# Reworked start-up table staging, split broadcast of the ids, an earlier place for one-hot building and a later one for the fourth dot round in a DLRM tower kernel

A Trainium2 kernel in raw Bass, reviewed for correctness before it was run.

## The reference

~~~python
import numpy as np
import jax
import jax.numpy as jnp
def _softmax(x, axis=-1):
    return jax.nn.softmax(x, axis=axis)
def _gelu(x):
    return jax.nn.gelu(x, approximate=True)
def _silu(x):
    return jax.nn.silu(x)
def _sigmoid(x):
    return jax.nn.sigmoid(x)
def _layernorm(x, axis=-1, eps=1e-05):
    m = jnp.mean(x, axis=axis, keepdims=True)
    v = jnp.var(x, axis=axis, keepdims=True)
    return (x - m) / jnp.sqrt(v + eps)
def _scatter_add(tgt, idx, src, axis=0):
    return tgt.at[idx].add(src)
def _segment_sum(src, seg, n):
    return jax.ops.segment_sum(src, seg, n)
kernel_name = 'mk_dlrm_tower_d1_rec_r8_bbb537'
def setup_inputs(seed: int=0):
    np.random.seed(seed)
    _w = jnp.asarray
    def _rec_inputs():
        import jax
        import jax.numpy as jnp
        _tk = jax.random.key(seed)
        dense_ctx = jax.random.normal(jax.random.fold_in(_tk, 190), (2048, 16), jnp.float32)
        ids = jnp.stack([jax.random.randint(jax.random.fold_in(_tk, 200 + f), (2048,), 0, v, jnp.int32) for f, v in enumerate([1000, 12500, 125000, 1250, 1000, 1250, 1000, 1250, 1250, 12500, 12500, 12500, 1000, 12500, 1250, 12500, 12500, 1000, 1000, 1250, 12500, 1250, 1250, 1250, 1000, 1250, 1000])], axis=1)
        tbl_0 = 0.05 * jax.random.normal(jax.random.fold_in(_tk, 500 + 0), (1000, 128), jnp.float32)
        tbl_1 = 0.05 * jax.random.normal(jax.random.fold_in(_tk, 500 + 1), (12500, 128), jnp.float32)
        tbl_2 = 0.05 * jax.random.normal(jax.random.fold_in(_tk, 500 + 2), (125000, 128), jnp.float32)
        tbl_3 = 0.05 * jax.random.normal(jax.random.fold_in(_tk, 500 + 3), (1250, 128), jnp.float32)
        tbl_4 = 0.05 * jax.random.normal(jax.random.fold_in(_tk, 500 + 4), (1000, 128), jnp.float32)
        tbl_5 = 0.05 * jax.random.normal(jax.random.fold_in(_tk, 500 + 5), (1250, 128), jnp.float32)
        tbl_6 = 0.05 * jax.random.normal(jax.random.fold_in(_tk, 500 + 6), (1000, 128), jnp.float32)
        tbl_7 = 0.05 * jax.random.normal(jax.random.fold_in(_tk, 500 + 7), (1250, 128), jnp.float32)
        tbl_8 = 0.05 * jax.random.normal(jax.random.fold_in(_tk, 500 + 8), (1250, 128), jnp.float32)
        tbl_9 = 0.05 * jax.random.normal(jax.random.fold_in(_tk, 500 + 9), (12500, 128), jnp.float32)
        tbl_10 = 0.05 * jax.random.normal(jax.random.fold_in(_tk, 500 + 10), (12500, 128), jnp.float32)
        tbl_11 = 0.05 * jax.random.normal(jax.random.fold_in(_tk, 500 + 11), (12500, 128), jnp.float32)
        tbl_12 = 0.05 * jax.random.normal(jax.random.fold_in(_tk, 500 + 12), (1000, 128), jnp.float32)
        tbl_13 = 0.05 * jax.random.normal(jax.random.fold_in(_tk, 500 + 13), (12500, 128), jnp.float32)
        tbl_14 = 0.05 * jax.random.normal(jax.random.fold_in(_tk, 500 + 14), (1250, 128), jnp.float32)
        tbl_15 = 0.05 * jax.random.normal(jax.random.fold_in(_tk, 500 + 15), (12500, 128), jnp.float32)
        tbl_16 = 0.05 * jax.random.normal(jax.random.fold_in(_tk, 500 + 16), (12500, 128), jnp.float32)
        tbl_17 = 0.05 * jax.random.normal(jax.random.fold_in(_tk, 500 + 17), (1000, 128), jnp.float32)
        tbl_18 = 0.05 * jax.random.normal(jax.random.fold_in(_tk, 500 + 18), (1000, 128), jnp.float32)
        tbl_19 = 0.05 * jax.random.normal(jax.random.fold_in(_tk, 500 + 19), (1250, 128), jnp.float32)
        tbl_20 = 0.05 * jax.random.normal(jax.random.fold_in(_tk, 500 + 20), (12500, 128), jnp.float32)
        tbl_21 = 0.05 * jax.random.normal(jax.random.fold_in(_tk, 500 + 21), (1250, 128), jnp.float32)
        tbl_22 = 0.05 * jax.random.normal(jax.random.fold_in(_tk, 500 + 22), (1250, 128), jnp.float32)
        tbl_23 = 0.05 * jax.random.normal(jax.random.fold_in(_tk, 500 + 23), (1250, 128), jnp.float32)
        tbl_24 = 0.05 * jax.random.normal(jax.random.fold_in(_tk, 500 + 24), (1000, 128), jnp.float32)
        tbl_25 = 0.05 * jax.random.normal(jax.random.fold_in(_tk, 500 + 25), (1250, 128), jnp.float32)
        tbl_26 = 0.05 * jax.random.normal(jax.random.fold_in(_tk, 500 + 26), (1000, 128), jnp.float32)
        _rk = jax.random.fold_in(_tk, 7)
        W_top1 = 0.0521996 * jax.random.normal(jax.random.fold_in(_tk, 801), (367, 512), jnp.float32)
        W_top2 = 0.0441942 * jax.random.normal(jax.random.fold_in(_tk, 802), (512, 256), jnp.float32)
        W_top3 = 0.0625 * jax.random.normal(jax.random.fold_in(_tk, 803), (256, 1), jnp.float32)
        b_top1 = jnp.zeros((512,), jnp.float32)
        b_top2 = jnp.zeros((256,), jnp.float32)
        return (dense_ctx, ids, tbl_0, tbl_1, tbl_2, tbl_3, tbl_4, tbl_5, tbl_6, tbl_7, tbl_8, tbl_9, tbl_10, tbl_11, tbl_12, tbl_13, tbl_14, tbl_15, tbl_16, tbl_17, tbl_18, tbl_19, tbl_20, tbl_21, tbl_22, tbl_23, tbl_24, tbl_25, tbl_26, W_top1, b_top1, W_top2, b_top2, W_top3)
    dense_ctx, ids, tbl_0, tbl_1, tbl_2, tbl_3, tbl_4, tbl_5, tbl_6, tbl_7, tbl_8, tbl_9, tbl_10, tbl_11, tbl_12, tbl_13, tbl_14, tbl_15, tbl_16, tbl_17, tbl_18, tbl_19, tbl_20, tbl_21, tbl_22, tbl_23, tbl_24, tbl_25, tbl_26, W_top1, b_top1, W_top2, b_top2, W_top3 = _rec_inputs()
    def _L0_rec_setup():
        import jax, jax.numpy as jnp
        import numpy as np
        def _tri_indices(num_feas):
            return np.array([i * num_feas + j for j in range(1, num_feas) for i in range(j)], dtype=np.int32)
        key = jax.random.key(seed)
        batch, num_feas, embed_dim = (2048, 27, 128)
        inputs = jax.random.normal(key, (batch, num_feas, embed_dim), dtype=jnp.float32)
        return {'inputs': inputs, 'num_feas': num_feas}
    _L0_rec_all = _L0_rec_setup()
    _L0_rec_in = {k: v for k, v in _L0_rec_all.items() if k in ()}
    del _L0_rec_all
    return {'dense_ctx': dense_ctx, 'ids': ids, 'tbl_0': tbl_0, 'tbl_1': tbl_1, 'tbl_2': tbl_2, 'tbl_3': tbl_3, 'tbl_4': tbl_4, 'tbl_5': tbl_5, 'tbl_6': tbl_6, 'tbl_7': tbl_7, 'tbl_8': tbl_8, 'tbl_9': tbl_9, 'tbl_10': tbl_10, 'tbl_11': tbl_11, 'tbl_12': tbl_12, 'tbl_13': tbl_13, 'tbl_14': tbl_14, 'tbl_15': tbl_15, 'tbl_16': tbl_16, 'tbl_17': tbl_17, 'tbl_18': tbl_18, 'tbl_19': tbl_19, 'tbl_20': tbl_20, 'tbl_21': tbl_21, 'tbl_22': tbl_22, 'tbl_23': tbl_23, 'tbl_24': tbl_24, 'tbl_25': tbl_25, 'tbl_26': tbl_26, 'W_top1': W_top1, 'b_top1': b_top1, 'W_top2': W_top2, 'b_top2': b_top2, 'W_top3': W_top3}
def reference(dense_ctx, ids, tbl_0, tbl_1, tbl_2, tbl_3, tbl_4, tbl_5, tbl_6, tbl_7, tbl_8, tbl_9, tbl_10, tbl_11, tbl_12, tbl_13, tbl_14, tbl_15, tbl_16, tbl_17, tbl_18, tbl_19, tbl_20, tbl_21, tbl_22, tbl_23, tbl_24, tbl_25, tbl_26, W_top1, b_top1, W_top2, b_top2, W_top3):
    import jax
    import jax.numpy as jnp
    def _L0_rec_ref(inputs, num_feas):
        import jax, jax.numpy as jnp
        import numpy as np
        def _tri_indices(num_feas):
            return np.array([i * num_feas + j for j in range(1, num_feas) for i in range(j)], dtype=np.int32)
        dot = jnp.einsum('bnd,bmd->bnm', inputs, inputs)
        idx = jnp.asarray(_tri_indices(num_feas))
        flat = dot.reshape(inputs.shape[0], num_feas * num_feas)
        return flat[:, idx]
    e = jnp.stack([tbl_0[ids[:, 0]], tbl_1[ids[:, 1]], tbl_2[ids[:, 2]], tbl_3[ids[:, 3]], tbl_4[ids[:, 4]], tbl_5[ids[:, 5]], tbl_6[ids[:, 6]], tbl_7[ids[:, 7]], tbl_8[ids[:, 8]], tbl_9[ids[:, 9]], tbl_10[ids[:, 10]], tbl_11[ids[:, 11]], tbl_12[ids[:, 12]], tbl_13[ids[:, 13]], tbl_14[ids[:, 14]], tbl_15[ids[:, 15]], tbl_16[ids[:, 16]], tbl_17[ids[:, 17]], tbl_18[ids[:, 18]], tbl_19[ids[:, 19]], tbl_20[ids[:, 20]], tbl_21[ids[:, 21]], tbl_22[ids[:, 22]], tbl_23[ids[:, 23]], tbl_24[ids[:, 24]], tbl_25[ids[:, 25]], tbl_26[ids[:, 26]]], axis=1)
    z = _L0_rec_ref(e, 27)
    z = z.reshape(z.shape[0], -1)
    h = jnp.concatenate([z, dense_ctx], axis=1)
    h = jnp.maximum(h @ W_top1 + b_top1, 0.0)
    h = jnp.maximum(h @ W_top2 + b_top2, 0.0)
    y = h @ W_top3
    return y
_drawn_inputs = setup_inputs
def setup_inputs(seed=0):
    import zlib
    import numpy as np
    out = dict(_drawn_inputs(seed))
    spreads = {'b_top1': (0.0, 0.1), 'b_top2': (0.0, 0.1)}
    factors = {}
    for name, (base, spread) in spreads.items():
        noise = np.random.default_rng([zlib.crc32(name.encode()), seed]).standard_normal(out[name].shape)
        drawn = base * np.exp(spread * noise) if base else spread * noise
        out[name] = jnp.asarray(drawn.astype(out[name].dtype))
    for name, factor in factors.items():
        out[name] = (out[name] * factor).astype(out[name].dtype)
    return out
~~~

## The kernel before

This version passed the check below.

~~~python
import concourse.bass as bass
from concourse import mybir
F32 = mybir.dt.float32
F32R = mybir.dt.float32r
F16 = mybir.dt.float16
I32 = mybir.dt.int32
ALU = mybir.AluOpType
ACT = mybir.ActivationFunctionType
P = 128
QUAD = 32
NF = 27
D = 128
BATCH = 2048
TILES = BATCH // P
PAIRS = TILES // 2
CTX = 16
H1, H2 = 512, 256
C1, C2 = H1 // P, H2 // P
SG = 4
RG = 8
ROUNDS = P // (SG * RG)
NJ = NF - 1
JS = 7
PICKED = (17, 18, 26, 24, 0, 12)
NPICK = len(PICKED)
GATHERED = [f for f in range(NF) if f not in PICKED]
VOCAB = 1000
VP = 125
VC = VOCAB // VP
PARTS = 2
NHOT = 3
TG = 4
GROUPS = [GATHERED[n:n + TG] for n in range(0, len(GATHERED), TG)]
NTG = len(GROUPS)
assert len(GROUPS[-1]) + 2 <= TG
FIRST_TILE = [("rows", 0), ("rows", 1), ("rows", 2), ("rows", 3), ("pick", 0), ("pick", 1),
              ("rows", 4), ("pick", 2), ("pick", 3), ("rows", 5), ("pick", 4), ("pick", 5)]
FIRST_OF_ALL = [("pick", 0), ("rows", 0), ("pick", 1), ("rows", 1), ("pick", 2), ("rows", 2),
                ("pick", 3), ("rows", 3), ("rows", 4), ("rows", 5), ("pick", 4), ("pick", 5)]
SECOND_TILE = [("rows", g) for g in range(NTG)]
BANKS = len(FIRST_TILE) + len(SECOND_TILE)
assert BANKS % 2 == 0
assert all(FIRST_OF_ALL.index(x) <= FIRST_TILE.index(x)
           for x in [("rows", NTG - 1)] + [("pick", k) for k in range(NPICK - NHOT, NPICK)])
def runs(features):
    out = []
    for k, f in enumerate(features):
        if out and out[-1][1] + out[-1][2] == f:
            out[-1] = (out[-1][0], out[-1][1], out[-1][2] + 1)
        else:
            out.append((k, f, 1))
    return out
def emb_count(i, h, kind, k):
    first = FIRST_OF_ALL if isinstance(i, int) and i == 0 else FIRST_TILE
    n = len(first) + SECOND_TILE.index((kind, k)) if h else first.index((kind, k))
    return BANKS * i + n + 1
def build(nc, dense_ctx, ids, tables, W1, b1, W2, b2, W3, out):
    ids_tiles = ids.rearrange("(p t) f -> p t f", t=TILES)
    ctx_tiles = dense_ctx.rearrange("(p t) c -> p t c", t=TILES)
    ids_rows = nc.dram_tensor("ids_rows", (NPICK, BATCH), F16, kind="Internal").ap()
    from contextlib import ExitStack
    stack = ExitStack()
    with stack:
        def sb(name, shape, dt=F32):
            return stack.enter_context(nc.sbuf_tensor(name, shape, dt))
        def ps(name, shape):
            return stack.enter_context(nc.psum_tensor(name, shape, F32))
        def sem(name):
            return stack.enter_context(nc.semaphore(name))
        ids_sb = [sb(f"ids_{h}", [P, NF], I32) for h in range(2)]
        ctx_sb = sb("ctx_sb", [P, 2, CTX])
        rows = [sb(f"rows_{h}", [P, len(GATHERED), D]) for h in range(2)]
        embT = sb("embT", [P, 2 * P, QUAD])
        dots = sb("dots", [P, JS, 2 * P])
        w1_sb = sb("w1_sb", [P, JS, H1])
        w2_sb = sb("w2_sb", [P, C1, H2])
        w3_sb = sb("w3_sb", [P, C2])
        b1_sb = sb("b1_sb", [P, C1])
        b2_sb = sb("b2_sb", [P, C2])
        h1_sb = sb("h1_sb", [P, C1, 2 * P])
        h2_sb = sb("h2_sb", [P, C2, 2 * P])
        y_sb = sb("y_sb", [P, TILES])
        ident = sb("ident", [P, P])
        ids_all = sb("ids_all", [P, TILES, NF], I32)
        ids_f32 = sb("ids_f32", [P, NPICK, TILES])
        ids_f16 = sb("ids_f16", [NPICK * TILES, P], F16)
        ids_bc = sb("ids_bc", [P, NPICK, BATCH], F16)
        row_of_i32 = sb("row_of_i32", [P, VC], I32)
        row_of = sb("row_of", [P, VC])
        table_f32 = [sb(f"table_f32_{n}", [P, VC * D]) for n in range(2)]
        parts = sb("parts", [P, NPICK, PARTS, VC * D], F32R)
        hot = sb("hot", [P, NHOT, VC, 2 * P], F32R)
        pE = [ps(f"pE_{n}", [P, TG, P]) for n in range(2)]
        pG = [ps(f"pG_{n}", [P, RG, P]) for n in range(2)]
        pM = [ps(f"pM_{n}", [P, 2, 2 * P]) for n in range(2)]
        pY = pM[0][:, 1, 0:2]
        pI = pM[0][:, 0, 0:P]
        w_loaded = sem("w_loaded")
        ids_all_loaded = sem("ids_all_loaded")
        ids_cast = sem("ids_cast")
        ids_turned = sem("ids_turned")
        ids_f16_made = sem("ids_f16_made")
        ids_rows_stored = sem("ids_rows_stored")
        ids_bc_loaded = sem("ids_bc_loaded")
        row_of_steps = sem("row_of_steps")
        table_loaded = [sem(f"table_loaded_{n}") for n in range(2)]
        part_s = sem("part_s")
        part_v = sem("part_v")
        w1_zeroed = sem("w1_zeroed")
        ident_steps = sem("ident_steps")
        zeroed = sem("zeroed")
        ids_loaded = [sem(f"ids_loaded_{h}") for h in range(2)]
        ctx_loaded = sem("ctx_loaded")
        arrived = [[sem(f"arrived_{h}_{g}") for g in range(NTG)] for h in range(2)]
        rows_free = sem("rows_free")
        tiles_begun = sem("tiles_begun")
        hot_made = sem("hot_made")
        emb_ready = sem("emb_ready")
        emb_copied = sem("emb_copied")
        multiplied = sem("multiplied")
        dots_v = sem("dots_v")
        dots_s = sem("dots_s")
        h1_summed = sem("h1_summed")
        h1_v, h1_s = sem("h1_v"), sem("h1_s")
        h2_summed = sem("h2_summed")
        h2_v, h2_s = sem("h2_v"), sem("h2_s")
        y_summed = sem("y_summed")
        y_copied = sem("y_copied")
        stored = sem("stored")
        W_DMAS = (NF - 1) + 1 + 4
        block = stack.enter_context(nc.Block())
        @block.sync
        def _(sp):
            def load_ids(h, i):
                sp.dma_start(ids_sb[h][:, :], ids_tiles[:, 2 * i + h, :]).then_inc(ids_loaded[h], 16)
            def load_ctx(i):
                sp.dma_start(ctx_sb[:, :, :], ctx_tiles[:, bass.ds(2 * i, 2), :]).then_inc(ctx_loaded, 16)
            def load_table(k):
                sp.dma_start(table_f32[k % 2][0:VP, :], tables[PICKED[k]].rearrange("(p c) d -> p (c d)", c=VC))\
                  .then_inc(table_loaded[k % 2], 16)
            load_ids(0, 0)
            sp.dma_start(ids_all[:, :, :], ids_tiles).then_inc(ids_all_loaded, 16)
            load_table(0)
            load_table(1)
            load_ids(1, 0)
            load_ctx(0)
            sp.wait_ge(ids_f16_made, 1)
            sp.dma_start(ids_rows.rearrange("f (t p) -> (f t) p", p=P), ids_f16[:, :]).then_inc(ids_rows_stored, 16)
            sp.wait_ge(ids_rows_stored, 16)
            sp.dma_start(ids_bc[:, :, :], ids_rows.partition_broadcast(P)).then_inc(ids_bc_loaded, 16)
            for k in range(2, NPICK):
                sp.wait_ge(part_v, k - 1)
                load_table(k)
            sp.wait_ge(w1_zeroed, 1)
            for j in range(1, NF):
                r, s, first = j // JS, j % JS, j * (j - 1) // 2
                sp.dma_start(w1_sb[QUAD * r:QUAD * r + j, s, :], W1[first:first + j, :]).then_inc(w_loaded, 16)
            sp.dma_start(w1_sb[0:CTX, 0, :], W1[NF * (NF - 1) // 2:, :]).then_inc(w_loaded, 16)
            sp.dma_start(w2_sb[:, :, :], W2.rearrange("(c p) n -> p c n", p=P)).then_inc(w_loaded, 16)
            sp.dma_start(w3_sb[:, :], W3.rearrange("(c p) o -> p (c o)", p=P),
                         allow_slow_non_contiguous=True).then_inc(w_loaded, 16)
            sp.dma_start(b1_sb[:, :], b1.rearrange("(c p) -> p c", p=P),
                         allow_slow_non_contiguous=True).then_inc(w_loaded, 16)
            sp.dma_start(b2_sb[:, :], b2.rearrange("(c p) -> p c", p=P),
                         allow_slow_non_contiguous=True).then_inc(w_loaded, 16)
            with sp.Fori(1, PAIRS) as i:
                for h in range(2):
                    sp.wait_ge(emb_ready, emb_count(i - 1, h, "rows", NTG - 1))
                    load_ids(h, i)
                load_ctx(i)
            sp.wait_ge(y_copied, PAIRS + 2)
            sp.dma_start(out.rearrange("(p t) o -> p (t o)", t=TILES), y_sb[:, :]).then_inc(stored, 16)
            sp.wait_ge(stored, 16)
        @block.gpsimd
        def _(pool):
            def gather_pair(i, first):
                for h in range(2):
                    if not first:
                        pool.wait_ge(emb_ready, emb_count(i - 1, h, "rows", NTG - 1))
                        pool.sem_inc(rows_free, 1)
                    pool.wait_ge(ids_loaded[h], 16 * i + 16)
                    pool.sem_inc(tiles_begun, 1)
                    for g in range(NTG):
                        for k, f in enumerate(GROUPS[g]):
                            pool.indirect_dma_start(
                                rows[h][:, TG * g + k, :], None, tables[f],
                                bass.IndirectOffsetOnAxis(ids_sb[h][:, f:f + 1], 0),
                            ).then_inc(arrived[h][g], 16)
            pool.memset(ident[:, :], 0.0).then_inc(ident_steps, 1)
            pool.iota(row_of_i32[:, :], [[1, VC]], base=0, channel_multiplier=VC).then_inc(row_of_steps, 1)
            pool.wait_ge(ident_steps, 1)
            pool.affine_select(out=ident[:, :], in_=ident[:, :], compare_op=ALU.not_equal, fill=1.0,
                               base=0, pattern=[[-1, P]], channel_multiplier=1).then_inc(ident_steps, 1)
            gather_pair(0, True)
            with pool.Fori(1, PAIRS) as i:
                gather_pair(i, False)
        @block.tensor
        def _(pe):
            def bank_free(n, i, first):
                if n >= 2 or not first:
                    pe.wait_ge(emb_copied, BANKS * i + n - 1)
            def transpose_group(h, g, n, i, first=False):
                pe.wait_ge(arrived[h][g], 16 * len(GROUPS[g]) * (i + 1))
                bank_free(n, i, first)
                for k in range(len(GROUPS[g])):
                    last = nc.tensor.transpose(pE[n % 2][:, k, :], rows[h][:, TG * g + k, :], ident[:, :])
                if g == NTG - 1 and h == 1:
                    pe.wait_ge(ctx_loaded, 16 * i + 16)
                    for k in range(2):
                        last = nc.tensor.transpose(pE[n % 2][0:CTX, TG - 2 + k, :], ctx_sb[:, k, :], ident[:, :])
                last.then_inc(emb_ready, 1)
            def pick(k, n, i, first=False):
                if first:
                    pe.wait_ge(part_v, k + 1)
                pe.wait_ge(hot_made, NPICK * i + k + 1)
                bank_free(n, i, first)
                for c in range(VC):
                    for part in range(PARTS):
                        last = nc.tensor.matmul(
                            pE[n % 2][:, 0:2, :].rearrange("p a b -> p (a b)"), parts[0:VP, k, part, D * c:D * c + D],
                            hot[0:VP, k % NHOT, c, :], start=(c + part == 0), stop=(c == VC - 1 and part == PARTS - 1))
                last.then_inc(emb_ready, 1)
            def multiply_round(h, k, i, first=False):
                if k == 0:
                    pe.wait_ge(emb_copied, BANKS * i + (len(FIRST_TILE), BANKS)[h])
                if not (first and k < 2):
                    pe.wait_ge(dots_v, 2 * ROUNDS * i + ROUNDS * h + k - 1)
                    pe.wait_ge(dots_s, 2 * ROUNDS * i + ROUNDS * h + k - 1)
                for n in range(RG):
                    s = P * h + SG * (RG * k + n)
                    last = nc.tensor.matmul(
                        pG[k % 2][:, n, 0:SG * NJ],
                        embT[:, s:s + SG, :].rearrange("p s f -> p (s f)"),
                        embT[:, s:s + SG, 1:NF], start=True, stop=True)
                last.then_inc(multiplied, 1)
            def layer1(n, rounds, at=0, size=2 * P):
                pe.wait_ge(dots_v, rounds)
                pe.wait_ge(dots_s, rounds)
                pe.wait_ge(y_copied, n + 1)
                for c in range(C1):
                    for s in range(JS):
                        last = nc.tensor.matmul(pM[c // 2][:, c % 2, 0:size], w1_sb[:, s, P * c:P * c + P],
                                                dots[:, s, at:at + size], start=(s == 0), stop=(s == JS - 1))
                    if c % 2:
                        last.then_inc(h1_summed, 1)
            def layer2(n, size=2 * P):
                pe.wait_ge(h1_s, 2 * n + 2)
                pe.wait_ge(h1_v, 2 * n + 2)
                for c in range(C2):
                    for k in range(C1):
                        last = nc.tensor.matmul(pM[c][:, 0, 0:size], w2_sb[:, k, P * c:P * c + P], h1_sb[:, k, 0:size],
                                                start=(k == 0), stop=(k == C1 - 1))
                    last.then_inc(h2_summed, 1)
            def layer3(n, size=2 * P):
                pe.wait_ge(h2_s, n + 1)
                pe.wait_ge(h2_v, n + 1)
                for h in range(size // P):
                    for k in range(C2):
                        last = nc.tensor.matmul(pY[:, h:h + 1], h2_sb[:, k, P * h:P * h + P],
                                                w3_sb[:, k:k + 1], start=(k == 0), stop=(k == C2 - 1))
                last.then_inc(y_summed, 1)
            def first_tile(i, first):
                for n, (kind, k) in enumerate(FIRST_OF_ALL if first else FIRST_TILE):
                    if kind == "rows":
                        transpose_group(0, k, n, i, first)
                        if not first and k < ROUNDS:
                            multiply_round(1, k, i - 1)
                    else:
                        pick(k, n, i, first)
            def second_tile(i, first, last):
                for g in range(NTG):
                    transpose_group(1, g, len(FIRST_TILE) + g, i, first)
                    if g == 0 and not first:
                        layer1(i - 1, 2 * ROUNDS * i)
                    if 1 <= g <= ROUNDS:
                        multiply_round(0, g - 1, i, first)
                    if g == 2 and not first:
                        layer2(i - 1)
                    if g == 3 and not first:
                        layer3(i - 1)
                if last:
                    pe.wait_ge(emb_copied, BANKS * (i + 1))
                    layer1(i, 2 * ROUNDS * i + ROUNDS, 0, P)
            pe.wait_ge(ident_steps, 2)
            pe.wait_ge(ids_cast, 1)
            nc.tensor.transpose(pI[0:NPICK * TILES, :], ids_f32[:, :, :].rearrange("p f t -> p (f t)"), ident[:, :])\
                .then_inc(ids_turned, 1)
            first_tile(0, True)
            pe.wait_ge(zeroed, 2)
            second_tile(0, True, False)
            pe.wait_ge(w_loaded, 16 * W_DMAS)
            with pe.Fori(1, PAIRS - 1) as i:
                first_tile(i, False)
                second_tile(i, False, False)
            first_tile(PAIRS - 1, False)
            second_tile(PAIRS - 1, False, True)
            multiply_round(1, 0, PAIRS - 1)
            layer2(PAIRS - 1, P)
            multiply_round(1, 1, PAIRS - 1)
            layer3(PAIRS - 1, P)
            multiply_round(1, 2, PAIRS - 1)
            multiply_round(1, 3, PAIRS - 1)
            layer1(PAIRS, 2 * ROUNDS * PAIRS, P, P)
            layer2(PAIRS, P)
            layer3(PAIRS, P)
        def copy_dots(copy, h, k, quadrants, done):
            for q in quadrants:
                for r in range(4):
                    j0, j1 = max(JS * r, 1), min(JS * r + JS, NF)
                    s0 = P * h + SG * RG * k + q
                    last = copy(
                        dots[QUAD * r:QUAD * r + QUAD, j0 - JS * r:j1 - JS * r, s0:s0 + SG * RG - SG + 1:SG]
                        .rearrange("p j n -> p n j"),
                        pG[k % 2][QUAD * q:QUAD * q + QUAD, :, NJ * q + j0 - 1:NJ * q + j1 - 1])
            last.then_inc(done, 1)
        def copy_embeddings(copy, bank, h, kind, k):
            if kind == "pick":
                f = PICKED[k]
                last = copy(embT[:, :, f], bank[:, 0:2, :].rearrange("p a b -> p (a b)"))
            else:
                if h == 1 and k == NTG - 1:
                    copy(dots[0:CTX, 0, :], bank[0:CTX, TG - 2:TG, :].rearrange("p a b -> p (a b)"))
                for at, f, count in runs(GROUPS[k]):
                    last = copy(embT[:, P * h:P * h + P, f:f + count].rearrange("p s f -> p f s"),
                                bank[:, at:at + count, :])
            last.then_inc(emb_copied, 1)
        @block.vector
        def _(dve):
            def make_hot(k, i, first):
                if k >= NHOT:
                    dve.wait_ge(emb_ready, emb_count(i, 0, "pick", k - NHOT))
                elif not first:
                    dve.wait_ge(emb_ready, emb_count(i - 1, 0, "pick", k + NHOT * ((NPICK - 1 - k) // NHOT)))
                for c in range(VC):
                    last = nc.vector.tensor_scalar(hot[0:VP, k % NHOT, c, :], ids_bc[0:VP, k, bass.ds(2 * P * i, 2 * P)],
                                                   row_of[0:VP, c:c + 1], None, ALU.is_equal)
                last.then_inc(hot_made, 1)
            def copy_round(h, k, i):
                dve.wait_ge(multiplied, 2 * ROUNDS * i + ROUNDS * h + k + 1)
                copy_dots(nc.vector.tensor_copy, h, k, (0, 1), dots_v)
            def relu1(n, size=2 * P):
                dve.wait_ge(h1_summed, 2 * n + 2)
                for c in (2, 3):
                    nc.vector.tensor_scalar(h1_sb[:, c, 0:size], pM[1][:, c % 2, 0:size], b1_sb[:, c:c + 1], 0.0,
                                            ALU.add, ALU.max).then_inc(h1_v, 1)
            def relu2(n, size=2 * P):
                dve.wait_ge(h2_summed, C2 * n + 2)
                nc.vector.tensor_scalar(h2_sb[:, 1, 0:size], pM[1][:, 0, 0:size], b2_sb[:, 1:2], 0.0,
                                        ALU.add, ALU.max).then_inc(h2_v, 1)
            def copy_y(n, at, size=2):
                dve.wait_ge(y_summed, n + 1)
                nc.vector.tensor_copy(y_sb[:, bass.ds(at, size)], pY[:, 0:size]).then_inc(y_copied, 1)
            def first_tile(i):
                for r in range(ROUNDS):
                    copy_round(1, r, i - 1)
                    if r % 2:
                        make_hot(r // 2, i, False)
                for k in range(2, NPICK):
                    make_hot(k, i, False)
            def second_tile(i):
                relu1(i - 1)
                copy_round(0, 0, i)
                copy_round(0, 1, i)
                relu2(i - 1)
                copy_round(0, 2, i)
                copy_y(i - 1, 2 * (i - 1))
                copy_round(0, 3, i)
            dve.wait_ge(ids_all_loaded, 16)
            for k, f in enumerate(PICKED):
                last = nc.vector.tensor_copy(ids_f32[:, k, :], ids_all[:, :, f])
            last.then_inc(ids_cast, 1)
            dve.wait_ge(row_of_steps, 1)
            nc.vector.tensor_copy(row_of[:, :], row_of_i32[:, :]).then_inc(row_of_steps, 1)
            for k in range(NPICK):
                dve.wait_ge(part_s, k + 1)
                nc.vector.tensor_tensor(parts[0:VP, k, 1, :], table_f32[k % 2][0:VP, :], parts[0:VP, k, 0, :],
                                        ALU.subtract).then_inc(part_v, 1)
                if k == 0:
                    dve.wait_ge(row_of_steps, 2)
                    dve.wait_ge(ids_bc_loaded, 16)
                if k < NHOT:
                    make_hot(k, 0, True)
            nc.vector.memset(embT[:, :, NF:QUAD], 0.0).then_inc(zeroed, 1)
            make_hot(NHOT, 0, True)
            nc.vector.memset(dots[:, :, :], 0.0).then_inc(zeroed, 1)
            nc.vector.memset(w1_sb[:, :, :], 0.0).then_inc(w1_zeroed, 1)
            for k in range(NHOT + 1, NPICK):
                make_hot(k, 0, True)
            nc.vector.memset(y_sb[:, :], 0.0).then_inc(y_copied, 1)
            dve.wait_ge(zeroed, 2)
            for r in range(ROUNDS):
                copy_round(0, r, 0)
            dve.wait_ge(w_loaded, 16 * W_DMAS)
            with dve.Fori(1, PAIRS - 1) as i:
                first_tile(i)
                second_tile(i)
            first_tile(PAIRS - 1)
            second_tile(PAIRS - 1)
            relu1(PAIRS - 1, P)
            copy_round(1, 0, PAIRS - 1)
            relu2(PAIRS - 1, P)
            copy_round(1, 1, PAIRS - 1)
            copy_y(PAIRS - 1, TILES - 2, 1)
            copy_round(1, 2, PAIRS - 1)
            copy_round(1, 3, PAIRS - 1)
            relu1(PAIRS, P)
            relu2(PAIRS, P)
            copy_y(PAIRS, TILES - 1, 1)
        @block.scalar
        def _(act):
            def copy_bank(h, n, kind, k, i):
                act.wait_ge(emb_ready, BANKS * i + n + 1)
                copy_embeddings(nc.scalar.copy, pE[n % 2], h, kind, k)
            def copy_round(h, k, i):
                act.wait_ge(multiplied, 2 * ROUNDS * i + ROUNDS * h + k + 1)
                copy_dots(nc.scalar.copy, h, k, (2, 3), dots_s)
            def relu1(n, size=2 * P):
                act.wait_ge(h1_summed, 2 * n + 1)
                for c in (0, 1):
                    nc.scalar.activation(h1_sb[:, c, 0:size], pM[0][:, c, 0:size], ACT.Relu, bias=b1_sb[:, c:c + 1])\
                        .then_inc(h1_s, 1)
            def relu2(n, size=2 * P):
                act.wait_ge(h2_summed, C2 * n + 1)
                nc.scalar.activation(h2_sb[:, 0, 0:size], pM[0][:, 0, 0:size], ACT.Relu, bias=b2_sb[:, 0:1])\
                    .then_inc(h2_s, 1)
            def first_tile(i, first):
                for n, (kind, k) in enumerate(FIRST_OF_ALL if first else FIRST_TILE):
                    copy_bank(0, n, kind, k, i)
                    if kind == "rows" and not first and k < ROUNDS:
                        copy_round(1, k, i - 1)
            def second_tile(i, first, last):
                for g in range(NTG):
                    copy_bank(1, len(FIRST_TILE) + g, "rows", g, i)
                    if g == 0 and not first:
                        relu1(i - 1)
                    if 1 <= g <= ROUNDS:
                        copy_round(0, g - 1, i)
                    if g == 2 and not first:
                        relu2(i - 1)
                if last:
                    relu1(i, P)
            act.wait_ge(ids_turned, 1)
            nc.scalar.copy(ids_f16[:, :], pI[0:NPICK * TILES, :]).then_inc(ids_f16_made, 1)
            for k in range(NPICK):
                act.wait_ge(table_loaded[k % 2], 16 * (k // 2) + 16)
                nc.scalar.copy(parts[0:VP, k, 0, :], table_f32[k % 2][0:VP, :]).then_inc(part_s, 1)
            first_tile(0, True)
            act.wait_ge(zeroed, 2)
            second_tile(0, True, False)
            act.wait_ge(w_loaded, 16 * W_DMAS)
            with act.Fori(1, PAIRS - 1) as i:
                first_tile(i, False)
                second_tile(i, False, False)
            first_tile(PAIRS - 1, False)
            second_tile(PAIRS - 1, False, True)
            copy_round(1, 0, PAIRS - 1)
            relu2(PAIRS - 1, P)
            for r in range(1, ROUNDS):
                copy_round(1, r, PAIRS - 1)
            relu1(PAIRS, P)
            relu2(PAIRS, P)
_TABLES = [f"tbl_{f}" for f in range(NF)]
_INS = ["dense_ctx", "ids", *_TABLES, "W_top1", "b_top1", "W_top2", "b_top2", "W_top3"]
def kernel(**inputs):
    import numpy as _np
    import concourse.bacc as _bacc
    from concourse import mybir as _mybir
    from concourse.bass_utils import run_bass_kernel_spmd as _run
    nc = _bacc.Bacc("TRN2", target_bir_lowering=False, num_devices=1)
    arrays, aps = {}, {}
    for name in _INS:
        a = _np.ascontiguousarray(inputs[name])
        arrays[f"in_{name}_dram"] = a
        aps[name] = nc.dram_tensor(f"in_{name}_dram", a.shape, _mybir.dt.from_np(a.dtype), kind="ExternalInput").ap()
    out = nc.dram_tensor("out_0_dram", (BATCH, 1), _mybir.dt.float32, kind="ExternalOutput").ap()
    build(nc, aps["dense_ctx"], aps["ids"], [aps[t] for t in _TABLES], aps["W_top1"], aps["b_top1"],
          aps["W_top2"], aps["b_top2"], aps["W_top3"], out)
    r = _run(nc, [arrays], core_ids=[0])
    return r.results[0]["out_0_dram"]
~~~

## The change

The change shortens the start-up and evens out the load of the steady loop. Four of the six small tables get a staging area at once, two of them in the not-yet-used second row buffer `rows[1]`. The ids broadcast is cut in two, so that the first pair's one-hot masks can start after a short transfer. The Vector engine builds the first three masks of the next pair during the current pair's second tile, and the last dot round of the first half moves behind the last transposes of the second tile.

~~~diff
--- before.py
+++ after.py
@@ -86,9 +86,12 @@
         ids_f16 = sb("ids_f16", [NPICK * TILES, P], F16)
         ids_bc = sb("ids_bc", [P, NPICK, BATCH], F16)
         row_of_i32 = sb("row_of_i32", [P, VC], I32)
         row_of = sb("row_of", [P, VC])
-        table_f32 = [sb(f"table_f32_{n}", [P, VC * D]) for n in range(2)]
+        stage = [sb(f"stage_{n}", [P, VC * D]) for n in range(2)]
+        late_rows = rows[1][:, :, :].rearrange("p f d -> p (f d)")
+        table_f32 = [stage[0][:, :], stage[1][:, :], late_rows[:, 0:VC * D], late_rows[:, VC * D:2 * VC * D],
+                     stage[0][:, :], stage[1][:, :]]
         parts = sb("parts", [P, NPICK, PARTS, VC * D], F32R)
         hot = sb("hot", [P, NHOT, VC, 2 * P], F32R)
         pE = [ps(f"pE_{n}", [P, TG, P]) for n in range(2)]
         pG = [ps(f"pG_{n}", [P, RG, P]) for n in range(2)]
@@ -100,11 +103,11 @@
         ids_cast = sem("ids_cast")
         ids_turned = sem("ids_turned")
         ids_f16_made = sem("ids_f16_made")
         ids_rows_stored = sem("ids_rows_stored")
-        ids_bc_loaded = sem("ids_bc_loaded")
+        ids_bc_loaded = [sem(f"ids_bc_loaded_{n}") for n in range(2)]
         row_of_steps = sem("row_of_steps")
-        table_loaded = [sem(f"table_loaded_{n}") for n in range(2)]
+        table_loaded = [sem(f"table_loaded_{k}") for k in range(NPICK)]
         part_s = sem("part_s")
         part_v = sem("part_v")
         w1_zeroed = sem("w1_zeroed")
         ident_steps = sem("ident_steps")
@@ -135,22 +138,25 @@
                 sp.dma_start(ids_sb[h][:, :], ids_tiles[:, 2 * i + h, :]).then_inc(ids_loaded[h], 16)
             def load_ctx(i):
                 sp.dma_start(ctx_sb[:, :, :], ctx_tiles[:, bass.ds(2 * i, 2), :]).then_inc(ctx_loaded, 16)
             def load_table(k):
-                sp.dma_start(table_f32[k % 2][0:VP, :], tables[PICKED[k]].rearrange("(p c) d -> p (c d)", c=VC))\
-                  .then_inc(table_loaded[k % 2], 16)
+                sp.dma_start(table_f32[k][0:VP, :], tables[PICKED[k]].rearrange("(p c) d -> p (c d)", c=VC))\
+                  .then_inc(table_loaded[k], 16)
+            sp.dma_start(ids_all[:, :, :], ids_tiles).then_inc(ids_all_loaded, 16)
             load_ids(0, 0)
-            sp.dma_start(ids_all[:, :, :], ids_tiles).then_inc(ids_all_loaded, 16)
-            load_table(0)
-            load_table(1)
+            for k in range(3):
+                load_table(k)
+            sp.wait_ge(ids_f16_made, 1)
+            sp.dma_start(ids_rows.rearrange("f (t p) -> (f t) p", p=P), ids_f16[:, :]).then_inc(ids_rows_stored, 16)
+            load_table(3)
+            sp.wait_ge(ids_rows_stored, 16)
+            for at, to in ((0, 2 * P), (2 * P, BATCH)):
+                sp.dma_start(ids_bc[:, :, at:to], ids_rows[:, at:to].partition_broadcast(P))\
+                  .then_inc(ids_bc_loaded[at > 0], 16)
             load_ids(1, 0)
             load_ctx(0)
-            sp.wait_ge(ids_f16_made, 1)
-            sp.dma_start(ids_rows.rearrange("f (t p) -> (f t) p", p=P), ids_f16[:, :]).then_inc(ids_rows_stored, 16)
-            sp.wait_ge(ids_rows_stored, 16)
-            sp.dma_start(ids_bc[:, :, :], ids_rows.partition_broadcast(P)).then_inc(ids_bc_loaded, 16)
-            for k in range(2, NPICK):
-                sp.wait_ge(part_v, k - 1)
+            for k in range(4, NPICK):
+                sp.wait_ge(part_v, k - 3)
                 load_table(k)
             sp.wait_ge(w1_zeroed, 1)
             for j in range(1, NF):
                 r, s, first = j // JS, j % JS, j * (j - 1) // 2
@@ -177,8 +183,10 @@
                 for h in range(2):
                     if not first:
                         pool.wait_ge(emb_ready, emb_count(i - 1, h, "rows", NTG - 1))
                         pool.sem_inc(rows_free, 1)
+                    if first and h == 1:
+                        pool.wait_ge(part_v, 4)
                     pool.wait_ge(ids_loaded[h], 16 * i + 16)
                     pool.sem_inc(tiles_begun, 1)
                     for g in range(NTG):
                         for k, f in enumerate(GROUPS[g]):
@@ -271,14 +279,15 @@
                 for g in range(NTG):
                     transpose_group(1, g, len(FIRST_TILE) + g, i, first)
                     if g == 0 and not first:
                         layer1(i - 1, 2 * ROUNDS * i)
-                    if 1 <= g <= ROUNDS:
+                    if 1 <= g < ROUNDS:
                         multiply_round(0, g - 1, i, first)
                     if g == 2 and not first:
                         layer2(i - 1)
                     if g == 3 and not first:
                         layer3(i - 1)
+                multiply_round(0, ROUNDS - 1, i, first)
                 if last:
                     pe.wait_ge(emb_copied, BANKS * (i + 1))
                     layer1(i, 2 * ROUNDS * i + ROUNDS, 0, P)
             pe.wait_ge(ident_steps, 2)
@@ -352,51 +361,62 @@
                 nc.vector.tensor_copy(y_sb[:, bass.ds(at, size)], pY[:, 0:size]).then_inc(y_copied, 1)
             def first_tile(i):
                 for r in range(ROUNDS):
                     copy_round(1, r, i - 1)
-                    if r % 2:
-                        make_hot(r // 2, i, False)
-                for k in range(2, NPICK):
+                for k in range(NHOT, NPICK):
                     make_hot(k, i, False)
-            def second_tile(i):
+            def second_tile(i, last):
+                if not last:
+                    make_hot(0, i + 1, False)
                 relu1(i - 1)
                 copy_round(0, 0, i)
                 copy_round(0, 1, i)
+                if not last:
+                    make_hot(1, i + 1, False)
                 relu2(i - 1)
                 copy_round(0, 2, i)
                 copy_y(i - 1, 2 * (i - 1))
+                if not last:
+                    make_hot(2, i + 1, False)
                 copy_round(0, 3, i)
+            def second_part(k):
+                dve.wait_ge(part_s, k + 1)
+                nc.vector.tensor_tensor(parts[0:VP, k, 1, :], table_f32[k][0:VP, :], parts[0:VP, k, 0, :],
+                                        ALU.subtract).then_inc(part_v, 1)
+            nc.vector.memset(w1_sb[:, :, :], 0.0).then_inc(w1_zeroed, 1)
             dve.wait_ge(ids_all_loaded, 16)
             for k, f in enumerate(PICKED):
                 last = nc.vector.tensor_copy(ids_f32[:, k, :], ids_all[:, :, f])
             last.then_inc(ids_cast, 1)
             dve.wait_ge(row_of_steps, 1)
             nc.vector.tensor_copy(row_of[:, :], row_of_i32[:, :]).then_inc(row_of_steps, 1)
-            for k in range(NPICK):
-                dve.wait_ge(part_s, k + 1)
-                nc.vector.tensor_tensor(parts[0:VP, k, 1, :], table_f32[k % 2][0:VP, :], parts[0:VP, k, 0, :],
-                                        ALU.subtract).then_inc(part_v, 1)
-                if k == 0:
-                    dve.wait_ge(row_of_steps, 2)
-                    dve.wait_ge(ids_bc_loaded, 16)
-                if k < NHOT:
-                    make_hot(k, 0, True)
+            for k in range(4):
+                second_part(k)
+            dve.wait_ge(row_of_steps, 2)
+            dve.wait_ge(ids_bc_loaded[0], 16)
+            make_hot(0, 0, True)
+            make_hot(1, 0, True)
+            second_part(4)
+            second_part(5)
+            make_hot(2, 0, True)
             nc.vector.memset(embT[:, :, NF:QUAD], 0.0).then_inc(zeroed, 1)
-            make_hot(NHOT, 0, True)
+            make_hot(3, 0, True)
             nc.vector.memset(dots[:, :, :], 0.0).then_inc(zeroed, 1)
-            nc.vector.memset(w1_sb[:, :, :], 0.0).then_inc(w1_zeroed, 1)
-            for k in range(NHOT + 1, NPICK):
+            for k in range(4, NPICK):
                 make_hot(k, 0, True)
             nc.vector.memset(y_sb[:, :], 0.0).then_inc(y_copied, 1)
             dve.wait_ge(zeroed, 2)
+            dve.wait_ge(ids_bc_loaded[1], 16)
             for r in range(ROUNDS):
                 copy_round(0, r, 0)
+                if r < NHOT:
+                    make_hot(r, 1, False)
             dve.wait_ge(w_loaded, 16 * W_DMAS)
             with dve.Fori(1, PAIRS - 1) as i:
                 first_tile(i)
-                second_tile(i)
+                second_tile(i, False)
             first_tile(PAIRS - 1)
-            second_tile(PAIRS - 1)
+            second_tile(PAIRS - 1, True)
             relu1(PAIRS - 1, P)
             copy_round(1, 0, PAIRS - 1)
             relu2(PAIRS - 1, P)
             copy_round(1, 1, PAIRS - 1)
@@ -432,19 +452,20 @@
                 for g in range(NTG):
                     copy_bank(1, len(FIRST_TILE) + g, "rows", g, i)
                     if g == 0 and not first:
                         relu1(i - 1)
-                    if 1 <= g <= ROUNDS:
+                    if 1 <= g < ROUNDS:
                         copy_round(0, g - 1, i)
                     if g == 2 and not first:
                         relu2(i - 1)
+                copy_round(0, ROUNDS - 1, i)
                 if last:
                     relu1(i, P)
             act.wait_ge(ids_turned, 1)
             nc.scalar.copy(ids_f16[:, :], pI[0:NPICK * TILES, :]).then_inc(ids_f16_made, 1)
             for k in range(NPICK):
-                act.wait_ge(table_loaded[k % 2], 16 * (k // 2) + 16)
-                nc.scalar.copy(parts[0:VP, k, 0, :], table_f32[k % 2][0:VP, :]).then_inc(part_s, 1)
+                act.wait_ge(table_loaded[k], 16)
+                nc.scalar.copy(parts[0:VP, k, 0, :], table_f32[k][0:VP, :]).then_inc(part_s, 1)
             first_tile(0, True)
             act.wait_ge(zeroed, 2)
             second_tile(0, True, False)
             act.wait_ge(w_loaded, 16 * W_DMAS)
~~~

## The check

The check is the build for the chip, then a run in the instruction-level simulator with its race detector on. The run must end, and the outputs must be finite and agree with the reference within bounds. The ways it can end:

A. it passes
B. a data race: two accesses to the same memory (SBUF, PSUM or DRAM) that nothing orders, a PSUM bank conflict among them
C. a semaphore race: a wait that different increments can meet, or an increment or clear that is not ordered with a wait and can change what the wait sees
D. deadlock or hang: instructions wait on each other for ever, whether the build finds the cycle, the simulator stops, or the run times out
E. NaN or inf turns up in an output or on the way
F. wrong values: finite, but they differ from the reference by more than the check allows
G. a read of memory that was never written or still holds another tile's data, or an access out of bounds
H. the build refuses the kernel: no space, an operand or instruction that the hardware rules do not allow, or a check of the builder such as low-precision accumulation
I. the chip stops the program with an error

## The review, before the run

**`rows[1]` as staging.** This is the riskiest reuse.
- `late_rows` holds 21*128 = 2688 columns, and tables 2 and 3 take columns 0:1024 and 1024:2048, so they fit and do not overlap.
- The writers are the SP loads. The readers are ACT's `parts` copy, after `act.wait_ge(table_loaded[k], 16)`, and DVE's subtraction, after `dve.wait_ge(part_s, k + 1)`.
- The next writer is the first gather with h = 1. It stands behind `pool.wait_ge(part_v, 4)`, which implies `second_part(3)` and therefore all reads of both tables. Later gathers into `rows[1]` come after that on Pool.

**`stage` reuse.** Tables 4 and 5 go to `stage[0]` and `stage[1]`. `sp.wait_ge(part_v, k - 3)` gives 1 and 2, which are the subtractions of tables 0 and 1. Each already waited for ACT's read. Each `table_loaded[k]` now counts a single DMA to 16.

**Start-up cycles.**
- SP waits for `ids_f16_made`, which needs `ids_all`, DVE's cast, Pool's `ident` and PE's transpose. None of these needs a table.
- Table 3 is issued after that wait and before DVE can block in `second_part(3)` for ever.
- `second_part(4)` needs ACT's fifth copy, which needs table 4, which needs `part_v` at 1. That value has been reached by then.
- ACT makes all six copies before its first bank copy, and none depends on a PE bank. `make_hot(3, 0, True)` is the first DVE step that waits for a pick, and pick 0 needs only `part_v` 1 and `hot_made` 1.

**`ids_bc` halves.** Pair 0 reads columns 0:256 after `ids_bc_loaded[0]`. Pair 1 onward reads the rest after `dve.wait_ge(ids_bc_loaded[1], 16)`, which precedes `make_hot(r, 1, False)`. The second load is in flight during the first reads, but the columns are disjoint. The highest slice is pair 7, 1792:2048, reached from i = 6.

**`hot` ring of three.**
- DVE's order is pair 0 masks 0..5 and pair 1 masks 0..2. Each loop trip then makes masks 3..5 of i and 0..2 of i + 1. The last trip, i = 6, makes pair 7's first three; `first_tile(7)` makes the other three, and `second_tile(7, True)` makes none.
- That is 48 increments, in the order of `NPICK * i + k + 1`.
- Masks 0..2 of pair i + 1 wait for picks 3..5 of pair i, at 18i + 9, 11 and 12. These are the last users of the slots, and PE reaches them before the second tile.
- In the prologue the integer 0 selects `FIRST_OF_ALL`, giving 7, 11 and 12. In the loop `(i + 1) - 1` is at least 1, so `FIRST_TILE` is right.
- Masks 3..5 wait for picks 0..2 of the same pair, whose masks are already made.

**Moved round.**
- `multiply_round(0, ROUNDS - 1, i, first)` follows the g = 5 transposes, and ACT's copy moves with it. Rounds 0..2 stay at g = 1..3, so there are still four, in order.
- It waits for both dot counters at 8i + 2, so round 1 has left `pG[1]`.
- Transposes g = 4 and 5 need `emb_copied` at 18i + 15 and 18i + 16. ACT reaches both without the fourth round.
- The round reads `embT` columns 96:128, while ACT's h = 1 copies write 128:256. The next pair's writes to 0:128 follow ACT's `copy_round(0, 3, i)`, which waits for `multiplied` at 8i + 4.
- In the last pair the round stands before `layer1`, which waits for 60 on both counters: 56 + 4.

**DVE order in the second tile.** Each inserted `make_hot` waits only on first-tile picks, so `relu1`, `relu2` and `copy_y` cannot form a cycle with PE's layers.

**Other checks found safe.**
- `w1_sb` is zeroed earlier, still before SP's `w1_zeroed` wait.
- `zeroed` still reaches 2 before `dots` and the `embT` padding are used.
- `row_of_steps` at 2 precedes the first mask.
- SBUF use is unchanged, and there are five more semaphores.
- PSUM banks (2 + 4 + 2) and the arithmetic are unchanged.

**Least trusted place.** The loop-carried mask for pair i + 1, with its wait formed from `i + 1 - 1`, deserves the least trust. Its counts agree with the order on PE.

Chances: A 0.90, B 0.03, C 0.01, D 0.02, E 0.005, F 0.01, G 0.01, H 0.01, I 0.005.

Forecast: A

## The result

The version passed the check.

## Which parts matter

Each of these was run through the same check:

- the change without its part at lines 90 to 106 (from `table_f32 = [sb(f"table_f32_{n}", [P, VC * D]) for n in range(2)]`) of the kernel before: was refused by the build ("IndexError: list index out of range /   line 494, in kernel: build(nc, aps["dense_ctx"], aps["ids"], [aps[t] for t in _TABLES], aps["W_top1"], aps["b_top1"], /   line 132, in build: @block.sync")

## Why

The version passed. The one run with a part left out settles little about ordering. Without lines 90 to 106, `table_f32` has two entries, and the new `for k in range(3):` loop on SP asks for a third. This fits the build's "IndexError: list index out of range" inside `@block.sync`. That run shows the new lists and the new indexing belong together; the run stopped before any access was simulated. The orderings below rest on the code, and every slip named is not run.

**`rows[1]` as a staging area.** Tables 2 and 3 take columns 0:2048 of 2688. ACT reads them after `act.wait_ge(table_loaded[k], 16)`. DVE reads them after `dve.wait_ge(part_s, k + 1)` and then raises `part_v`. The first gather into `rows[1]` stands behind `pool.wait_ge(part_v, 4)`, so it follows both readers of both tables. Without that wait, `ids_loaded[1]` would be the last wait before the gather, and it says nothing about ACT's or DVE's reads of tables 2 and 3: a race.

**`stage` used twice.** Tables 4 and 5 wait with `sp.wait_ge(part_v, k - 3)`, for values 1 and 2, which mark the subtractions of tables 0 and 1. A threshold lower by one would let table 4 overwrite `stage[0]` while it was still needed.

**The start-up chain.** On SP, `sp.wait_ge(ids_f16_made, 1)` follows the load of `ids_all` and precedes table 3. What it needs is DVE's cast, Pool's `ident`, PE's transpose and ACT's copy. On DVE the cast stands before `second_part(0)`. On Pool `ident` stands before the wait on `part_v`. On ACT the fp16 copy stands before the table copies. None of them waits for a later table, so no cycle forms.

**The split broadcast.** Pair 0 reads columns 0:256, behind `dve.wait_ge(ids_bc_loaded[0], 16)`. Pair 1's first mask stands after `dve.wait_ge(ids_bc_loaded[1], 16)`. Each half has its own semaphore, so the completion of one cannot fill the count of the other.

**Masks one pair ahead.** Three `hot` slots serve six picks, so masks 0 to 2 of pair i + 1 must wait for picks 3 to 5 of pair i.
- In the loop, `emb_count` uses `FIRST_TILE` and gives 18i + 9, 11 and 12.
- The prologue calls pass the integer 0, select `FIRST_OF_ALL`, and give 7, 11 and 12.
- If the loop used the prologue's order, the count 18i + 7 would mark ("rows", 4), which comes before pick 3, and DVE could overwrite a mask PE still needs.

The DVE order also matches PE's threshold `NPICK * i + k + 1`. The prologue makes nine masks, the six trips make 36, and the tail makes three, 48 in all.

**The moved dot round.** PE and ACT both move round 3 behind g = 5, so both still issue rounds 0 to 3 in order. Its wait of 8i + 2 on both dot counters means round 1 has left `pG[1]`. The place before `if last:` is essential. In the last pair `layer1` waits for 60 on both counters, which includes round 3. Had the round stood after that block on PE, `layer1` would come first in PE's queue and wait for copies whose `multiplied` count a later PE instruction supplies: a hang.

The evidence does not show which of these waits would be caught by the check if it were missing, nor whether the change saves time.

## On a chip

Not run on a chip: the pass says nothing about the gain in time or about how the chip rounds the `float32r` parts of the table split. The SBUF and DMA skill pages say a DMA issued from GpSimd can stall while the Vector engine holds the shared port pair in a 2-port mode, so the masks moved into the second tile could delay Pool's gathers if they run in such a mode; that affects speed, not order.

## The review in hindsight

The forecast was right. The deciding steps were the chains that end each borrowed buffer's use: `part_s` to `part_v` to `pool.wait_ge(part_v, 4)` for `rows[1]`, and the counts 18i + 9, 11 and 12 for the `hot` ring, checked for the prologue's order as well as the loop's. The review also closed the last-pair case of the moved round by computing 56 + 4 = 60 and noting that the round stands before `layer1`, which is where a hang would have come from.

The place it trusted least, the wait formed from `i + 1 - 1`, was a reasonable choice, since two bank orders meet there, and it was worked out with numbers. It did not spell out `dots`, whose columns the delayed round's copies still write. That too is ordered: PE issues `layer1(i - 1, 2 * ROUNDS * i)` before those rounds, and the copies wait on `multiplied`. This gap did not affect the result.

## What to carry to other kernels

When a buffer lends idle space at start-up, follow the chain from every temporary reader to the first real writer; here the chain runs through `part_s` and `part_v` and ends at `pool.wait_ge(part_v, 4)`. When work moves ahead by one trip, recompute its slot-release counts for prologue, loop and last trip separately, above all when the prologue uses another order. When DMAs in flight need to be told apart, give each its own semaphore, as the Trainium skill's DMA page advises, and change the lists and their indexing together: the run without the new lists did not build.
